# A change to a kernel

A Trainium2 kernel in raw Bass. Each change is traced through the code before it is run; then its result is given, and at the end why.

## The inputs

From the reference program:

~~~python
kernel_name = 'mk_audio_tower_d2_tok_audfeat512_r4_273de5'
~~~

The reference program's inputs, by name, type and shape:

~~~text
x: float32 [32, 250, 64]
L0_tok_W0: float32 [128, 256]
L0_tok_b0: float32 [128]
L0_tok_W1: float32 [128, 512]
L0_tok_b1: float32 [128]
L0_tok_W2: float32 [128, 1024]
L0_tok_b2: float32 [128]
L0_tok_pos: float32 [1, 250, 128]
L0_attn_A_real: float32 [64]
L0_attn_A_imag: float32 [64]
L0_attn_B_mat: float32 [64, 128]
L0_attn_C_mat: float32 [128, 64]
L0_attn_D_vec: float32 [128]
L0_ffn_Wg: float32 [128, 16]
L0_ffn_bg: float32 [16]
L0_ffn_We: float32 [16, 128, 128]
L0_ffn_be: float32 [16, 128]
L1_attn_Wq: float32 [128, 128]
L1_attn_bq: float32 [128]
L1_attn_Wk: float32 [128, 128]
L1_attn_bk: float32 [128]
L1_attn_Wv: float32 [128, 128]
L1_attn_bv: float32 [128]
L1_attn_Wa: float32 [128, 128]
L1_attn_ba: float32 [128]
L1_ffn_switch_w: float32 [16, 128]
L1_ffn_switch_b: float32 [16]
L1_ffn_expert_w: float32 [16, 128, 128]
L1_ffn_expert_b: float32 [16, 128]
~~~

## The kernel

This version passes the check below. Parts that the changes do not touch are left out, as marked.

~~~python
from contextlib import ExitStack
import concourse.bass as bass
from concourse import mybir
ALU = mybir.AluOpType
ACT = mybir.ActivationFunctionType
AX_X = mybir.AxisListType.X
F32 = mybir.dt.float32
BF16 = mybir.dt.bfloat16
I32 = mybir.dt.int32
P = 128
B = 32
S_IN = 250
D_IN = 64
PATCH = 16
L = S_IN - PATCH + 1
BU = 2
W = BU * L
U = B // BU
NTOK = B * L
TAPS = PATCH // 2
XT = S_IN - 1
N_STATE = 64
E = 16
LN_EPS = 1e-5
ATTN_EPS = 1e-6
TILE = 128
TPB = 2
LP = TPB * TILE
NT = BU * TPB
CAP = int(1.2 * NTOK / E)
EM = CAP // P
# ... lines 32 to 35 left out
NSLOT = FILLS * FILL * P
HEAD = U * NT * P - NTOK
ROW = P + 3
RES_BUFS = 4
NOWHERE = 1.0e6
DT = 0.01
DAMP_MIN = 0.0005
LN_EXP = "natural_log_exp_and_others"
# ... lines 44 to 50 stand in the diff
    [(f"level{s}", 32) for s in LEVELS] + [("first_wins", NT * E), ("expert_id", E), ("slot_of", NT), ("token", NT)]
C_OFF = {}
# ... lines 53 to 56 left out
def kernel_body(nc, ins, slots, out):
    ctx = ExitStack()
    with ctx:
        def sb(name, shape, dt=F32):
            return ctx.enter_context(nc.sbuf_tensor(name, shape, dt))
# ... lines 62 to 66 left out
        def const(name):
            a, b = C_OFF[name]
            return cst[:, a:b]
# ... lines 70 to 76 left out
        cols = sb("cols", [P, 16])
# ... lines 78 to 88 left out
        rstd = sb("rstd", [P, W])
# ... lines 90 to 99 left out
        be0 = sb("be0", [E, P])
        gs = sb("gs", [B, 8 * E])
        gT = sb("gT", [E, B])
# ... lines 103 to 106 left out
        wsel = [sb(f"wsel{i}", [P, BU, P]) for i in range(2)]
        ffn = sb("ffn", [P, W])
        wqkav = sb("wqkav", [P, 4, P])
        bv = sb("bv", [P, P])
        u3 = [sb(f"u3{i}", [P, BU, LP]) for i in range(2)]
# ... lines 112 to 115 left out
        qs = [sb(f"qs{i}", [P, BU * LP]) for i in range(2)]
        prod = {n: sb(f"prod{n}", [P, BU * LP // n]) for n in (2, 4, 8, 16, 32, 64)}
        near = sb("near", [P, NT, 32])
# ... lines 119 to 140 stand in the diff
        plain = [sb(f"plain{i}", [P, NT, P]) for i in range(2)]
        empty = sb("empty", [P, FILL, ROW])
# ... lines 143 to 157 left out
        bk = [p[:, i, :] for p in pair for i in range(2)]
        near_ps, far_ps = pair[1], pair[2]
        names = """
# ... lines 161 to 164 left out
            gate_pe gate_dve gate_act pick_ready wsel0 wsel1
            ffn_y ffn_done h2 h2T h2_ready stats3 agg3 log3 rstd3 u3_normed u3T u3_ready
# ... lines 167 to 175 stand in the diff
        names += [f"done{i}" for i in range(RES_BUFS)]
        s = {n: sem(n) for n in names}
        def units(eng, body, depth):
            for u in range(U + depth):
                body(u, u % 2)
        def live(u, k=0):
            return not isinstance(u, int) or 0 <= u - k < U
        def need(eng, name, value):
            if not isinstance(value, int) or value > 0:
                eng.wait_ge(s[name], value)
        def dma_slot(eng, name, u, par):
            each = 16 * (NT if name == "sent" else 2)
            eng.wait_ge(s[f"{name}{par}"], u // 2 * each if isinstance(u, int) else (u - par) * (each // 2))
        def seg(t, u):
            return t[:, bass.ds(u * W + (HEAD if t is h else 0), W)]
        def by_token(u):
            return h[:, bass.ds(u * (NT * P), NT * P)].rearrange("p (m f) -> p m f", m=NT)
        def two(ap):
            return ap.rearrange("p (b t) -> p b t", b=BU)
# ... lines 195 to 202 left out
        def _(sp):
# ... lines 204 to 261 left out
            for par in range(2):
                sp.wait_ge(s[f"sent{par}"], 16 * NT * U // 2)
                sp.wait_ge(s[f"plain_out{par}"], 32 * U // 2)
            sp.wait_ge(s["pads_ready"], PADS)
            for e in range(E):
                sp.dma_start(rows[e], slots[e * CAP:e * CAP + EM * P, :].rearrange("(p m) c -> p m c", m=EM))\
                  .then_inc(s[f"rows_in{e}"], 16)
                if e % 2:
                    for half in range(2):
                        first = (e - 1 + half) * CAP + EM * P
# ... lines 272 to 274 left out
        def _(pool):
            pool.memset(empty[:, :, :], 0.0).then_inc(s["empty_ready"], 1)
            pool.wait_ge(s["empty_ready"], 1)
            pool.memset(empty[:, :, ROW - 1:ROW].bitcast(I32), int(NOWHERE)).then_inc(s["empty_ready"], 1)
            for t in q + k:
                pool.memset(t[:, :, L:LP], 0.0).then_inc(s["pads_ready"], 1)
            for t in a:
                pool.memset(t[:, :, L:LP], 1.0).then_inc(s["pads_ready"], 1)
# ... lines 283 to 285 left out
            pool.memset(cand[:, :, E:E + 1], 0.5).then_inc(s["pads_ready"], 1)
            pool.memset(attn[:, :, :, :], 0.0).then_inc(s["pads_ready"], 1)
            pool.memset(rests[:, :, 0:ROW - 1], 0.0).then_inc(s["pads_ready"], 1)
            pool.memset(rests[:, :, ROW - 1:ROW].bitcast(I32), int(NOWHERE)).then_inc(s["pads_ready"], 1)
            for t in rest_ut:
                pool.memset(t[:, :, :], 0.0).then_inc(s["pads_ready"], 1)
            for t in rest_res:
# ... lines 293 to 307 stand in the diff
            def scatter(e):
                need(pool, "res_ready", e + 1)
                for m in range(EM):
                    pool.indirect_dma_start(
                        out=out, out_offset=bass.IndirectOffsetOnAxis(ap=rows[e][:, m, P + 2:P + 3].bitcast(I32), axis=0),
# ... lines 313 to 320 left out
            for par in range(2):
                pool.wait_ge(s[f"plain_out{par}"], 32 * U // 2)
# ... lines 323 to 332 left out
        def _(pe):
# ... lines 334 to 339 left out
            def conv(u, par, a, b):
                for j in range(a, b):
                    mm = pe.matmul(psH[par][:, 0:W], wconv[:, j, :], xin[par][:, :, 2 * j:2 * j + L],
# ... lines 343 to 345 left out
            def body(u, par):
# ... lines 347 to 365 left out
                if live(v):
                    need(pe, "sq1", v + 1)
                    need(pe, "std1", v)
                    pe.matmul(psV[:, 0:W], const("mean"), sq[:, :], start=True, stop=True).then_inc(s["var1"], 1)
                if live(u):
                    conv(u, par, 4, 6)
                if live(y):
                    need(pe, "sq2_ready", y + 1)
                    need(pe, "std2_ready", y)
                    pe.matmul(psV2[:, 0:W], const("mean"), sq2[:, :], start=True, stop=True).then_inc(s["var2"], 1)
                if live(u):
                    conv(u, par, 6, 7)
                if live(v):
                    need(pe, "u1_ready", v + 1)
                    need(pe, "vin_ready", v)
                    pe.matmul(psB[:, 0:W], ssm_in[:, :], u1[:, :], start=True, stop=True).then_inc(s["bu"], 1)
# ... lines 382 to 388 left out
            pe.wait_ge(s["msum_ready"], U)
            pe.wait_ge(s["h0"], U)
            pe.wait_ge(s["vin_ready"], U)
            pe.wait_ge(s["h1"], U)
            pe.matmul(gps[0:B, 0:E], msum[:, :], wg[:, :], start=True, stop=True).then_inc(s["gate_pe"], 1)
            pe.wait_ge(s["gate_dve"], 2)
            pe.matmul(bk[1][0:E, 0:B], gs[:, 3 * E:4 * E], const("ident")[0:B, 0:B], start=True, stop=True)
            pe.matmul(bk[2][0:1, 0:B], pick_f[:, :], const("ident")[0:B, 0:B], start=True, stop=True)\
# ... lines 397 to 403 stand in the diff
            def near_level(n, b, kk, qq):
                for m in range(TPB):
                    for g in range(4):
                        at = b * LP + m * TILE + 32 * g
                        mm = pe.matmul(near_at(n, b)[32 * g:32 * g + 32, m * 32:m * 32 + 32],
                                       kk[:, at:at + 32], qq[:, at:at + 32], start=True, stop=True)
                return mm
            def far_level(b, kk, qq, size):
                for m in range(b * TPB, b * TPB + TPB):
                    for at in range(0, TILE, 2 * size):
                        c = m * TILE + at
                        mm = pe.matmul(far_ps[at:at + size, 0, c + size:c + 2 * size], kk[:, c:c + size],
                                       qq[:, c + size:c + 2 * size], start=True, stop=True)
                return mm
            def turned(dst, src, m):
                b, second = m // TPB, m % TPB
                n = L - TILE if second else TILE
                c = b * L + second * TILE
                return pe.transpose(dst[0:n, m * P:(m + 1) * P], src[:, c:c + n], const("ident"))
            def body(u, par):
# ... lines 424 to 430 stand in the diff
                    need(pe, "grown", v_ * LV + n)
                    for b in range(BU):
                        if size < 32:
# ... lines 434 to 449 stand in the diff
                    need(pe, "cross_placed", y + 1)
                    need(pe, "v_ready", y + 1)
                    for b in range(BU):
                        pe.matmul(far_ps[:, b, 0:P + 1], attn[:, b, 0, :], v[yp][:, b * TPB, :], start=True, stop=True)
                        pe.matmul(far_ps[:, b, P + 1:2 * P + 2], attn[:, b, 1, :], v[yp][:, b * TPB, :],
                                  start=True, stop=False)
                        mm = pe.matmul(far_ps[:, b, P + 1:2 * P + 2], attn[:, b, 2, :], v[yp][:, b * TPB + 1, :],
                                       start=False, stop=True)
# ... lines 458 to 533 stand in the diff
                    pe.matmul(bk[7][:, 96:96 + NT * E], upper_bf[:, :], oh[:, 0:NT * E], start=True, stop=False,
                              skip_group_check=True)
                    for d in range(1, NT + 1):
# ... lines 537 to 542 stand in the diff
            pe.wait_ge(s["grown"], U * LV)
            for c in range(4):
# ... lines 545 to 551 stand in the diff
                pe.wait_ge(s[f"rows_in{e}"], 16)
                need(pe, "ut_ready", e - 1)
                for m in range(EM):
                    mm = pe.transpose(bk[4 + e % 2][:, m * P:(m + 1) * P], rows[e][:, m, 0:P], const("ident"))
                mm.then_inc(s["rowsT"], 1)
            def expert(e):
                need(pe, "ut_ready", e + 1)
                need(pe, "res_part", e - 1)
                for m in range(EM):
                    mm = pe.matmul(bk[6 + e % 2][:, m * P:(m + 1) * P], ut[e % 2][:, m, :], wexp_c[:, e, :],
                                   start=True, stop=True)
                mm.then_inc(s["expert_y"], 1)
            def turn_rest(t):
                pe.wait_ge(s[f"rest_in{t}"], 32)
                need(pe, "rest_ut_ready", t - 1)
                pe.transpose(bk[t % 2][:, 0:P], rests[:, t, 0:P], const("ident")).then_inc(s["restT"], 1)
            def expert_rest(t):
                need(pe, "rest_ut_ready", t + 1)
                need(pe, "rest_part", t - 1)
                for half in range(2):
                    mm = pe.matmul(bk[2 + t % 2][:, 0:P], rest_ut[t % 2][:, half, :], wexp_c[:, 2 * t + half, :],
                                   start=(half == 0), stop=(half == 1))
                mm.then_inc(s["rest_y"], 1)
# ... lines 575 to 584 left out
        def _(act):
            def body(u, par):
# ... lines 587 to 602 left out
                if live(y):
# ... lines 604 to 608 left out
                    act.activation(rstd2[:, :], std2[:, :], ACT.Exp, scale=-0.5).then_inc(s["rstd2_ready"], 1)
            act.preload_act_table_set("sqrt_and_others")
            act.dma_start(xin[0][:, :, :], ins["x2"][:, 0:BU, :]).then_inc(s["x0"], 16)
            act.dma_start(cols[:, :], ins["cols"]).then_inc(s["cols_in"], 16)
# ... lines 613 to 620 left out
            act.activation(gs[:, 2 * E:3 * E], gs[:, E:2 * E], ACT.Exp).then_inc(s["gate_act"], 1)
            act.wait_ge(s["gate_dve"], 4)
            act.wait_ge(s["pads_ready"], PADS)
            def rstd_of(n, stage, t):
                need(act, f"agg{stage}", n + 1)
                act.activation(t["log"][:, :], t["agg"][:, :, 1], ACT.Ln, bias=eps[:, :]).then_inc(s[f"log{stage}"], 1)
                need(act, f"log{stage}", n + 1)
                act.activation(t["rstd"][:, :], t["log"][:, :], ACT.Exp, scale=-0.5).then_inc(s[f"rstd{stage}"], 1)
            def body(u, par):
                w, v_, y = u - 1, u - 2, u - 3
                wp, yp = 1 - par, 1 - par
                if live(u):
                    need(act, "ffn_y", u + 1)
                    need(act, "h2", u)
                    for b in range(BU):
                        at = bass.ds(u * BU + b, 1)
# ... lines 637 to 645 stand in the diff
                if live(u):
                    need(act, "h2T", u + 1)
                    ht = by_token(u).rearrange("p (b t) f -> p b t f", b=BU)
# ... lines 649 to 669 stand in the diff
                    for g in range(4):
# ... lines 671 to 685 stand in the diff
                        act.copy(attn[lo:lo + n, :, 0:3:2, lo + n:lo + 2 * n],
                                 far_ps[lo:lo + n, 0, :].rearrange("p (b t c) -> p b t c", b=BU, t=TPB)
                                 [:, :, :, lo + n:lo + 2 * n]).then_inc(s["far_placed"], 1)
                    need(act, "lv128", v_ + 1)
                    act.copy(attn[:, :, 1, :], far_ps[:, 1, 0:BU * P].rearrange("p (b c) -> p b c", b=BU))\
                       .then_inc(s["cross_placed"], 1)
                if live(u):
                    need(act, "u3T", u + 1)
                    act.copy(u3[par][:, :, :].rearrange("p b t -> p (b t)"), bk[6]).then_inc(s["u3_ready"], 1)
                if live(y):
# ... lines 696 to 698 left out
                    for m in range(NT):
                        pl = act.activation(plain[yp][:, m, :], pay[yp][:, m, 0:P], ACT.Identity,
                                            scale=r0["gain"][:, m:m + 1], bias=r0["lift"][:, m:m + 1])
                    pl.then_inc(s["plain_ready"], 1)
            units(act, body, 4)
            for c in range(4):
                need(act, "wexp_mm", c + 1)
                act.copy(wexp_c[:, 4 * c:4 * c + 4, :].rearrange("p e f -> p (e f)"), bk[c]).then_inc(s["wexp_ready"], 1)
            def turn_rows(e):
                need(act, "rowsT", e + 1)
                need(act, "expert_y", e - 1)
                act.copy(ut[e % 2][:, :, :].rearrange("p m r -> p (m r)"), bk[4 + e % 2]).then_inc(s["ut_ready"], 1)
# ... lines 711 to 722 left out
        def _(dve):
# ... lines 724 to 730 left out
            def then(ins):
                steps[0] += 1
                ins.then_inc(s["dve_setup"], 1)
                dve.wait_ge(s["dve_setup"], steps[0])
# ... lines 735 to 850 left out
            dve.wait_ge(s["gate_pe"], 1)
            then(stt(g(0), bk[0][0:B, 0:E], 1.0 / L, gate_b[:, :], ALU.mult, ALU.add))
            then(dve.tensor_reduce(g1(0), g(0), AX_X, ALU.max))
            ts(g(1), g(0), g1(0), None, ALU.subtract).then_inc(s["gate_dve"], 1)
# ... lines 855 to 862 left out
            then(tt(g(5), g(4), const("expert_id")[0:B, :], ALU.mult))
            dve.tensor_reduce(pick_f[:, :], g(5), AX_X, ALU.add).then_inc(s["gate_dve"], 1)
            dve.wait_ge(s["gate_pe"], 2)
            dve.tensor_copy(pick[:, :], bk[2][0:1, 0:B]).then_inc(s["pick_ready"], 1)
# ... lines 867 to 876 stand in the diff
                x = ap.rearrange("p (n two c) -> p n two c", two=2, c=size)
                return x[:, :, 0, :], x[:, :, 1, :]
            def route(ap):
                return ap.rearrange("p (m o) -> p m o", o=1).to_broadcast([P, NT, E])
            def per_expert(ap):
                return ap.rearrange("p (o e) -> p o e", o=1).to_broadcast([P, NT, E])
            def body(u, par):
                w, v_, y, z = u - 1, u - 2, u - 3, u - 4
                wp, vp, yp, zp = 1 - par, par, 1 - par, par
                kf = k[vp][:, :, :].rearrange("p b t -> p (b t)")
                af = a[vp][:, :, :].rearrange("p b t -> p (b t)")
                def level(n, size):
                    if not live(v_):
                        return
                    nb = near[:, :, :].rearrange("p (b m) c -> p b m c", b=BU)
                    need(dve, f"lv{size}", v_ * 2 + 2)
                    if size == 1:
                        need(dve, "near_placed", v_ * 4)
                        m = const("diag32").rearrange("p (x o c) -> p x o c", x=1, o=1).to_broadcast([P, BU, TPB, 32])
                        tt(nb, near_both(0), m, ALU.mult)\
                            .then_inc(s["diag_ready"], 1)
                    else:
                        need(dve, "grown", v_ * LV + n)
                    block = af if size == 1 else prod[size][:, :]
                    tl, tr = halves(block, 1)
                    ql, qr = halves(qs[vp][:, :], size)
                    kl, kr = halves(kf, size)
                    if size < 64:
                        tt(prod[2 * size][:, :], tl[:, :, 0], tr[:, :, 0], ALU.mult)
                    else:
                        qr, tl = qr[:, 1::2], tl[:, 1::2]
                        kl, tr = kl[:, 0::2], tr[:, 0::2]
                    shape = [P, BU * LP // size // 2 if size < 64 else BU, size]
                    tt(qr, qr, tl.to_broadcast(shape), ALU.mult)
                    if size == 1:
                        need(dve, "diag_ready", v_ + 1)
                    last = tt(kl, kl, tr.to_broadcast(shape), ALU.mult)
                    if size < 32:
                        m = const(f"level{size}").bitcast(I32).rearrange("p (o c) -> p o c", o=1)
                        m = m.rearrange("p (x o) c -> p x o c", x=1).to_broadcast([P, BU, TPB, 32])
                        last = dve.copy_predicated(nb, m, near_both(n + 1))
                    last.then_inc(s["grown"], 1)
                def stats(name, n, t, src):
                    for m in range(NT):
                        st = dve.bn_stats(t["stats"][:, m, :], src[:, m, :])
                    st.then_inc(s[f"stats{name}"], 1)
                def aggregate(name, t):
# ... lines 924 to 953 stand in the diff
                        dma_slot(dve, "sent", y, yp)
                    old = by_token(y)
                    for m in range(NT):
                        b, t = m // TPB, m % TPB
# ... lines 958 to 1038 stand in the diff
                    need(dve, "a_ready", w + 1)
                    if live(y):
                        need(dve, "lv128", y + 1)
# ... lines 1042 to 1068 stand in the diff
                need(dve, "expert_y", e + 1)
                if e >= RES_BUFS:
# ... lines 1071 to 1096 left out
def kernel(**inputs):
# ... lines 1098 to 1108 left out
    cols = [col(i["L0_tok_b0"]), col(i["L0_tok_b1"]), col(i["L0_tok_b2"]),
            col(np.concatenate([i["L0_attn_A_real"]] * 2)), col(np.concatenate([i["L0_attn_A_imag"]] * 2)),
            col(i["L0_attn_D_vec"]), col(i["L1_attn_bq"]), col(i["L1_attn_bk"]), col(i["L1_attn_ba"])]
    cols = np.concatenate(cols + [z] * (16 - len(cols)), axis=1)
# ... lines 1113 to 1119 left out
        "wswitch": np.ascontiguousarray(i["L1_ffn_switch_w"].T), "bswitch": np.tile(i["L1_ffn_switch_b"], (P, 1)),
# ... lines 1121 to 1126 left out
    args, sent = {}, {}
    for name, a in arrays.items():
        sent[f"in_{name}"] = a
        args[name] = nc.dram_tensor(f"in_{name}", a.shape, _mybir.dt.from_np(a.dtype), kind="ExternalInput").ap()
    slots = nc.dram_tensor("slots", (NSLOT, ROW), F32, kind="Internal").ap()
# ... lines 1132 to 1148 left out
        "token": p[:, None] + tile // TPB * L + tile % TPB * TILE,
# ... lines 1150 to 1154 left out
~~~

## The check

Each version is built for the chip and then run in the instruction-level simulator with its race detector on. The run must end, and the outputs must be finite and agree with the reference within bounds. A version can fail by a data race, a semaphore race, a deadlock, NaN or inf, wrong values, a read of memory that it has not written, or a refusal by the build. The simulator fills memory that was never written with NaN and refuses most reads of bytes that still belong to an earlier tile.

## Change 1, to the kernel above

~~~diff
--- before.py
+++ after.py
@@ -44,7 +44,7 @@
 SIGMOID = "sigmoid_and_others"
 WB_IN = 16 * 9
 PADS = 2 * 4 + 9
-R_STEPS = 11
+R_STEPS = 10
 LV = 7
 LEVELS = [1, 2, 4, 8, 16]
 CONSTS = [("ident", P), ("center", P), ("mean", P), ("ones", P), ("upper", P), ("diag32", 32)] + \
@@ -119,22 +119,21 @@
         attn = sb("attn", [P, BU, 3, P])
         den = sb("den", [P, BU, TPB])
         rden = sb("rden", [P, BU, TPB])
-        u4 = sb("u4", [P, NT * P])
+        h3f = sb("h3f", [P, NT * P])
         h2f = sb("h2f", [P, W])
         u3t = sb("u3t", [P, NT, P])
-        u4t = sb("u4t", [P, NT, P])
         ln = [{n: sb(f"ln{i}_{n}", [P, NT] + w)
                for n, w in (("stats", [6]), ("agg", [2]), ("log", []), ("rstd", []), ("shift", []))}
               for i in (3, 4)]
         wswitch = sb("wswitch", [P, E])
+        wswitch_c = sb("wswitch_c", [P, E])
         bswitch = sb("bswitch", [P, E])
         upper_bf = sb("upper_bf", [P, P], BF16)
         ones_bf = sb("ones_bf", [P, P], BF16)
-        r1 = {n: sb(f"r_{n}", [P, NT, E]) for n in "logit shifted exps first rank ranked".split()}
+        r1 = {n: sb(f"r_{n}", [P, NT, E]) for n in "raw logit shifted exps rank ranked".split()}
         cand = sb("cand", [P, NT, E + 1])
-        turn_dve = sb("turn_dve", [1, 2])
         onehot = sb("onehot", [P, NT, E], BF16)
-        r0 = {n: sb(f"r0_{n}", [P, NT]) for n in "top best total prob rank base over slotf tok scale gain lift".split()}
+        r0 = {n: sb(f"r0_{n}", [P, NT]) for n in "top best total rank base over slotf gain lift".split()}
         slot = [sb(f"slot{i}", [P, NT], I32) for i in range(2)]
         seen = sb("seen", [P, E])
         pay = [sb(f"pay{i}", [P, NT, ROW]) for i in range(2)]
@@ -167,9 +166,9 @@
             q_mm k_mm a_mm v_mm q_ready k_ready a_ready v_ready
             qs_ready lv1 lv2 lv4 lv8 lv16 lv32 lv64 lv128 diag_ready grown near_placed far_placed cross_placed
             av den_ready rden_ready h3
-            stats4 agg4 log4 rstd4 shift4 u4_normed u4T u4_ready logits
-            r_dve r_shifted exps_ready onehot_ready prob_ready ranks ranks_read ranked marked slot_parts
-            slot_ready plain_ready plain_out0 plain_out1 sent0 sent1
+            stats4 agg4 log4 rstd4 shift3 h3T h3T_ready logits
+            r_dve exps_ready onehot_ready base_ready prob_ready ranks ranks_read ranked rank_ready tok_ready
+            slot_parts slot_ready plain_ready plain_out0 plain_out1 sent0 sent1
             wexp_mm wexp_ready rowsT ut_ready expert_y res_part res_ready
             restT rest_ut_ready rest_y rest_part rest_ready rest_done0 rest_done1""".split()
         names += [f"rows_in{e}" for e in range(E)] + [f"rest_in{t}" for t in range(E // 2)]
@@ -293,15 +292,30 @@
                 pool.memset(t[:, :], 0.0).then_inc(s["pads_ready"], 1)
             pool.wait_ge(s["pads_ready"], PADS)
             def body(u, par):
-                y = u - 4
-                yp = par
-                if live(y):
-                    need(pool, "slot_ready", y + 1)
+                z = u - 4
+                zp = par
+                if live(z):
+                    need(pool, "h3", z + 1)
+                    pool.tensor_scalar(pay[zp][:, :, P + 2].bitcast(I32), const("token"), float(z * W), None, ALU.add)\
+                        .then_inc(s["tok_ready"], 1)
+                    need(pool, "rank_ready", z + 1)
+                    need(pool, "base_ready", z + 1)
+                    pool.tensor_scalar(r0["over"][:, :], r0["rank"][:, :], float(CAP), NOWHERE, ALU.is_gt, ALU.mult)
+                    pool.tensor_tensor(r0["slotf"][:, :], r0["rank"][:, :], r0["base"][:, :], ALU.add)\
+                        .then_inc(s["slot_parts"], 1)
+                    need(pool, "slot_parts", z + 1)
+                    if live(z, 2):
+                        dma_slot(pool, "sent", z, zp)
+                    pool.tensor_tensor(slot[zp][:, :], r0["slotf"][:, :], r0["over"][:, :], ALU.add)\
+                        .then_inc(s["slot_ready"], 1)
+                    need(pool, "slot_ready", z + 1)
+                    need(pool, "tok_ready", z + 1)
+                    need(pool, "prob_ready", z + 1)
                     for m in range(NT):
                         pool.indirect_dma_start(
-                            out=slots, out_offset=bass.IndirectOffsetOnAxis(ap=slot[yp][:, m:m + 1], axis=0),
-                            in_=pay[yp][:, m, :], in_offset=None, bounds_check=last_slot, oob_is_err=False)\
-                            .then_inc(s[f"sent{yp}"], 16)
+                            out=slots, out_offset=bass.IndirectOffsetOnAxis(ap=slot[zp][:, m:m + 1], axis=0),
+                            in_=pay[zp][:, m, :], in_offset=None, bounds_check=last_slot, oob_is_err=False)\
+                            .then_inc(s[f"sent{zp}"], 16)
             pool.wait_ge(s["prefilled"], 16 * FILLS)
             last_slot = pool.to_reg(E * CAP - 1)
             units(pool, body, 4)
@@ -397,7 +411,8 @@
               .then_inc(s["gate_pe"], 1)
             pe.wait_ge(s["gate_dve"], 3)
             pe.matmul(bk[3][:, 0:B], const("ones")[0:E, :], gT[:, :], start=True, stop=True)
-            pe.matmul(bk[4][:, 0:B], be0[:, :], gT[:, :], start=True, stop=True).then_inc(s["gate_pe"], 1)
+            pe.matmul(bk[4][:, 0:B], be0[:, :], gT[:, :], start=True, stop=True)
+            pe.matmul(bk[5][:, 0:E], const("center"), wswitch[:, :], start=True, stop=True).then_inc(s["gate_pe"], 1)
             pe.wait_ge(s["gate_dve"], 4)
             pe.wait_ge(s["pads_ready"], PADS)
             pe.wait_ge(s["route_bf"], 2)
@@ -424,7 +439,6 @@
                 w, v_, y = u - 1, u - 2, u - 3
                 wp, vp, yp = 1 - par, par, 1 - par
                 kf = k[vp][:, :, :].rearrange("p b t -> p (b t)")
-                qf = q[vp][:, :, :].rearrange("p b t -> p (b t)")
                 def level(n, size):
                     if not live(v_):
                         return
@@ -434,16 +448,9 @@
                             near_level(n + 1, b, kf, qs[vp]).then_inc(s[f"lv{size}"], 1)
                         else:
                             far_level(b, kf, qs[vp], size).then_inc(s[f"lv{size}"], 1)
-                def projection(i, name):
-                    pe.matmul(two(bk[i % 2][:, 0:W]), wqkav[:, i, :], u3[wp][:, :, 0:L], start=True, stop=True)\
+                def projection(i, bank, name):
+                    pe.matmul(two(bk[bank][:, 0:W]), wqkav[:, i, :], u3[wp][:, :, 0:L], start=True, stop=True)\
                       .then_inc(s[name], 1)
-                if live(v_):
-                    need(pe, "qs_ready", v_ + 1)
-                    need(pe, "k_ready", v_ + 1)
-                    need(pe, "q_ready", v_ + 1)
-                    for b in range(BU):
-                        near_level(0, b, kf, qf)
-                        near_level(1, b, kf, qs[vp]).then_inc(s["lv1"], 1)
                 if live(y):
                     need(pe, "near_placed", y * 4 + 4)
                     need(pe, "far_placed", y * 3 + 3)
@@ -458,76 +465,74 @@
                     mm.then_inc(s["av"], 1)
                 level(1, 2)
                 if live(u):
-                    if isinstance(u, int):
-                        pe.wait_ge(s[f"wsel{par}"], 32 * (u // 2 + 1))
-                    else:
-                        pe.wait_ge(s[f"wsel{par}"], (u - par) * 16 + 32)
-                    need(pe, "a_ready", w)
+                    pe.wait_ge(s[f"wsel{par}"], 32 * (u // 2 + 1))
+                    need(pe, "v_ready", w)
                     for b in range(BU):
                         mm = pe.matmul(bk[0][:, b * L:(b + 1) * L], wsel[par][:, b, :],
                                        u2[:, bass.ds(u * W + b * L, L)], start=True, stop=True)
                     mm.then_inc(s["ffn_y"], 1)
-                if live(w):
-                    if live(u):
-                        need(pe, "ffn_done", u + 1)
-                    else:
-                        need(pe, "a_ready", w)
-                    need(pe, "u3_ready", w + 1)
-                    projection(0, "q_mm")
+                if live(y):
+                    need(pe, "h3", y + 1)
+                    need(pe, "u3_ready", min(u, U))
+                    for m in range(NT):
+                        mm = pe.transpose(bk[6][:, m * P:(m + 1) * P], pay[yp][:, m, 0:P], const("ident"))
+                    mm.then_inc(s["h3T"], 1)
                 level(2, 4)
                 if live(w):
-                    need(pe, "q_ready", w + 1)
-                    projection(2, "a_mm")
+                    need(pe, "u3_ready", w + 1)
+                    need(pe, "k_ready", w)
+                    projection(0, 1, "q_mm")
+                if live(y):
+                    need(pe, "h3T_ready", y + 1)
+                    need(pe, "ranks_read", y)
+                    for m in range(NT):
+                        mm = pe.matmul(bk[7][:, m * E:(m + 1) * E], h3f[:, m * P:(m + 1) * P], wswitch_c[:, :],
+                                       start=True, stop=True)
+                    mm.then_inc(s["logits"], 1)
+                level(3, 8)
                 if live(u):
                     need(pe, "h2", u + 1)
                     need(pe, "u3_ready", u)
                     for m in range(NT):
                         mm = turned(bk[6], h2f, m)
                     mm.then_inc(s["h2T"], 1)
-                level(3, 8)
                 if live(w):
-                    need(pe, "v_ready", w)
-                    projection(1, "k_mm")
-                if live(y):
-                    need(pe, "u4_normed", y + 1)
                     if live(u):
-                        need(pe, "h2_ready", u + 1)
-                    for m in range(NT):
-                        mm = pe.transpose(bk[6][:, m * P:(m + 1) * P], u4t[:, m, :], const("ident"))
-                    mm.then_inc(s["u4T"], 1)
+                        need(pe, "ffn_done", u + 1)
+                    else:
+                        need(pe, "v_ready", w)
+                    projection(2, 0, "a_mm")
                 level(4, 16)
-                if live(y):
-                    need(pe, "u4_ready", y + 1)
-                    need(pe, "ranks_read", y)
-                    for m in range(NT):
-                        mm = pe.matmul(bk[7][:, m * E:(m + 1) * E], u4[:, m * P:(m + 1) * P], wswitch[:, :],
-                                       start=True, stop=True)
-                    mm.then_inc(s["logits"], 1)
+                if live(w):
+                    need(pe, "q_ready", w + 1)
+                    projection(1, 1, "k_mm")
                 if live(v_):
                     need(pe, "far_placed", v_ * 3)
                     need(pe, "h3", v_)
                 level(5, 32)
+                level(6, 64)
                 if live(w):
+                    need(pe, "qs_ready", w + 1)
                     need(pe, "k_ready", w + 1)
-                    for m in range(NT):
-                        mm = pe.matmul(bk[1][:, m * P:(m + 1) * P],
-                                       u3[wp][:, m // TPB, (m % TPB) * TILE:(m % TPB + 1) * TILE], wqkav[:, 3, :],
-                                       start=True, stop=True)
-                    mm.then_inc(s["v_mm"], 1)
-                level(6, 64)
+                    need(pe, "q_ready", w + 1)
+                    kw = k[wp][:, :, :].rearrange("p b t -> p (b t)")
+                    qw = q[wp][:, :, :].rearrange("p b t -> p (b t)")
+                    for b in range(BU):
+                        near_level(0, b, kw, qw)
+                        near_level(1, b, kw, qs[wp]).then_inc(s["lv1"], 1)
                 if live(v_):
                     need(pe, "grown", v_ * LV + 7)
                     for b in range(BU):
                         mm = pe.matmul(far_ps[:, 1, b * P:(b + 1) * P], kf[:, b * LP:b * LP + TILE],
                                        qs[vp][:, b * LP + TILE:(b + 1) * LP], start=True, stop=True)
                     mm.then_inc(s["lv128"], 1)
-                if live(u):
-                    need(pe, "u3_normed", u + 1)
-                    if live(y):
-                        need(pe, "u4_ready", y + 1)
+                if live(w):
+                    need(pe, "a_ready", w + 1)
                     for m in range(NT):
-                        mm = pe.transpose(bk[6][:, m * P:(m + 1) * P], u3t[:, m, :], const("ident"))
-                    mm.then_inc(s["u3T"], 1)
+                        mm = pe.matmul(bk[0][:, m * P:(m + 1) * P],
+                                       u3[wp][:, m // TPB, (m % TPB) * TILE:(m % TPB + 1) * TILE], wqkav[:, 3, :],
+                                       start=True, stop=True)
+                    mm.then_inc(s["v_mm"], 1)
                 if live(y):
                     need(pe, "onehot_ready", y + 1)
                     oh = onehot[:, :, :].rearrange("p m e -> p (m e)")
@@ -537,6 +542,11 @@
                         mm = pe.matmul(bk[7][:, 96 + d * E:96 + (NT + 1) * E], ones_bf[:, :], oh[:, 0:(NT + 1 - d) * E],
                                        start=False, stop=(d == NT), skip_group_check=True)
                     mm.then_inc(s["ranks"], 1)
+                if live(u):
+                    need(pe, "u3_normed", u + 1)
+                    for m in range(NT):
+                        mm = pe.transpose(bk[6][:, m * P:(m + 1) * P], u3t[:, m, :], const("ident"))
+                    mm.then_inc(s["u3T"], 1)
             units(pe, body, 4)
             pe.wait_ge(s["a_ready"], U)
             pe.wait_ge(s["v_ready"], U)
@@ -545,7 +555,7 @@
                 pe.matmul(bk[c], const("center"), wexp[:, 4 * c:4 * c + 4, :].rearrange("p e f -> p (e f)"),
                           start=True, stop=True).then_inc(s["wexp_mm"], 1)
             pe.wait_ge(s["h3"], U)
-            pe.wait_ge(s["u4_ready"], U)
+            pe.wait_ge(s["h3T_ready"], U)
             pe.wait_ge(s["ranks_read"], U)
             pe.wait_ge(s["wexp_ready"], 4)
             def turn_rows(e):
@@ -637,9 +647,12 @@
                         f = act.activation(ffn[:, b * L:(b + 1) * L], bk[0][:, b * L:(b + 1) * L], ACT.Identity,
                                            bias=gbias[:, at], scale=gate[:, at])
                     f.then_inc(s["ffn_done"], 1)
+                if live(y):
+                    need(act, "h3T", y + 1)
+                    act.copy(h3f[:, :], bk[6]).then_inc(s["h3T_ready"], 1)
                 if live(w):
                     need(act, "q_mm", w + 1)
-                    act.activation(q[wp][:, :, 0:L], two(bk[0][:, 0:W]), ACT.Relu, bias=cols[:, 6:7])\
+                    act.activation(q[wp][:, :, 0:L], two(bk[1][:, 0:W]), ACT.Relu, bias=cols[:, 6:7])\
                        .then_inc(s["q_ready"], 1)
                 if live(y):
                     rstd_of(y, 4, ln[1])
@@ -649,21 +662,21 @@
                     hp = bk[6].rearrange("p (b t f) -> p b t f", b=BU, t=TPB)
                     act.copy(ht[:, :, 0, :], hp[:, :, 0, :])
                     act.copy(ht[0:L - TILE, :, 1, :], hp[0:L - TILE, :, 1, :]).then_inc(s["h2_ready"], 1)
-                if live(y):
-                    need(act, "shift4", y + 1)
-                    for m in range(NT):
-                        nm = act.activation(u4t[:, m, :], pay[yp][:, m, 0:P], ACT.Identity,
-                                            scale=ln[1]["rstd"][:, m:m + 1], bias=ln[1]["shift"][:, m:m + 1])
-                    nm.then_inc(s["u4_normed"], 1)
+                act.preload_act_table_set(SIGMOID)
+                if live(w):
+                    need(act, "a_mm", w + 1)
+                    act.activation(a[wp][:, :, 0:L], two(bk[0][:, 0:W]), ACT.Sigmoid, bias=cols[:, 8:9])\
+                       .then_inc(s["a_ready"], 1)
+                act.preload_act_table_set(LN_EXP)
                 if live(w):
                     need(act, "k_mm", w + 1)
                     act.activation(k[wp][:, :, 0:L], two(bk[1][:, 0:W]), ACT.Relu, bias=cols[:, 7:8])\
                        .then_inc(s["k_ready"], 1)
-                if live(y):
-                    need(act, "u4T", y + 1)
-                    act.copy(u4[:, :], bk[6]).then_inc(s["u4_ready"], 1)
                 if live(u):
                     rstd_of(u, 3, ln[0])
+                if live(y):
+                    need(act, "r_dve", y * R_STEPS + 4)
+                    act.activation(r1["exps"][:, :, :], r1["shifted"][:, :, :], ACT.Exp).then_inc(s["exps_ready"], 1)
                 if live(v_):
                     need(act, "av", v_)
                     need(act, "grown", v_ * LV + 5)
@@ -671,15 +684,13 @@
                         act.copy(attn[32 * g:32 * g + 32, :, 0:3:2, 32 * g:32 * g + 32],
                                  near[32 * g:32 * g + 32, :, :].rearrange("p (b t) c -> p b t c", b=BU))\
                            .then_inc(s["near_placed"], 1)
-                act.preload_act_table_set(SIGMOID)
-                if live(w):
-                    need(act, "a_mm", w + 1)
-                    act.activation(a[wp][:, :, 0:L], two(bk[0][:, 0:W]), ACT.Sigmoid, bias=cols[:, 8:9])\
-                       .then_inc(s["a_ready"], 1)
-                act.preload_act_table_set(LN_EXP)
-                if live(y):
-                    need(act, "r_shifted", y + 1)
-                    act.activation(r1["exps"][:, :, :], r1["shifted"][:, :, :], ACT.Exp).then_inc(s["exps_ready"], 1)
+                if live(u):
+                    need(act, "shift3", u + 1)
+                    need(act, "u3T", u)
+                    for m in range(NT):
+                        nm = act.activation(u3t[:, m, :], by_token(u)[:, m, :], ACT.Identity,
+                                            scale=ln[0]["rstd"][:, m:m + 1], bias=ln[0]["shift"][:, m:m + 1])
+                    nm.then_inc(s["u3_normed"], 1)
                 if live(v_):
                     need(act, "lv64", v_ * 2 + 2)
                     for lo, n in ((0, 32), (64, 32), (0, 64)):
@@ -867,10 +878,9 @@
             dve.tensor_copy(gT[:, :], bk[1][0:E, 0:B]).then_inc(s["gate_dve"], 1)
             dve.wait_ge(s["gate_pe"], 3)
             then(dve.tensor_copy(gate[:, :], bk[3][:, 0:B]))
+            dve.tensor_copy(wswitch_c[:, :], bk[5][:, 0:E])
             dve.tensor_copy(gbias[:, :], bk[4][:, 0:B]).then_inc(s["gate_dve"], 1)
             then(dve.memset(seen[:, :], 0.0))
-            then(dve.memset(turn_dve[:, :], 0.0))
-            then(dve.tensor_copy(r0["tok"][:, :], const("token")))
             dve.wait_ge(s["gate_dve"], 4)
             dve.wait_ge(s["pads_ready"], PADS)
             def halves(ap, size):
@@ -924,30 +934,33 @@
                     for m in range(NT):
                         ag = dve.bn_aggr(t["agg"][:, m, :], t["stats"][:, m, :])
                     ag.then_inc(s[f"agg{name}"], 1)
-                def normalise(t, dst, src):
-                    for m in range(NT):
-                        nm = ts(dst[:, m, :], src[:, m, :], t["agg"][:, m, 0:1], t["rstd"][:, m:m + 1],
-                                ALU.subtract, ALU.mult)
-                    return nm
-                def shift(name, n, t):
-                    need(dve, f"rstd{name}", n + 1)
-                    need(dve, f"agg{name}", n + 1)
-                    stt(t["shift"][:, :], t["agg"][:, :, 0], -1.0, t["rstd"][:, :], ALU.mult, ALU.mult)\
-                        .then_inc(s[f"shift{name}"], 1)
                 r = r1
                 def step(ins):
                     ins.then_inc(s["r_dve"], 1)
                 def after(unit, count):
                     need(dve, "r_dve", unit * R_STEPS + count)
                 level(0, 1)
+                if live(z):
+                    need(dve, "ranks", z + 1)
+                    need(dve, "ranks_read", z)
+                    need(dve, "rank_ready", z)
+                    rk = bk[7][:, 96:96 + (NT + 1) * E].rearrange("p (m e) -> p m e", e=E)
+                    step(tt(r["rank"][:, :, :], rk[:, 0:NT, :], per_expert(seen[:, :]), ALU.add))
                 if live(y):
                     need(dve, "av", y + 1)
                     pd = far_ps[:, :, 0:TPB * (P + 1)].rearrange("p b (t f) -> p b t f", t=TPB)
                     ts(den[:, :, :], pd[:, :, :, P], ATTN_EPS, None, ALU.add).then_inc(s["den_ready"], 1)
+                if live(z):
+                    after(z, 10)
+                    tt(seen[:, :], rk[:, NT, :], seen[:, :], ALU.add).then_inc(s["ranks_read"], 1)
+                    tt(r["ranked"][:, :, :], r["rank"][:, :, :], onehot[:, :, :], ALU.mult).then_inc(s["ranked"], 1)
                 if live(y):
                     need(dve, "den_ready", y + 1)
                     dve.reciprocal(rden[:, :, :], den[:, :, :]).then_inc(s["rden_ready"], 1)
-                level(1, 2)
+                if live(z):
+                    need(dve, "ranked", z + 1)
+                    need(dve, "slot_ready", z)
+                    dve.tensor_reduce(r0["rank"][:, :], r["ranked"][:, :, :], AX_X, ALU.add).then_inc(s["rank_ready"], 1)
                 if live(y):
                     need(dve, "rden_ready", y + 1)
                     if live(y, 2):
@@ -958,81 +971,52 @@
                         mx = stt(pay[yp][:, m, 0:P], pd[:, b, t, 0:P], rden[:, b, t:t + 1], old[:, m, :],
                                  ALU.mult, ALU.add)
                     mx.then_inc(s["h3"], 1)
+                level(1, 2)
+                if live(y):
+                    need(dve, "h3", y + 1)
+                    stats(4, y, ln[1], pay[yp][:, :, 0:P])
+                level(2, 4)
                 if live(u):
                     need(dve, "ffn_done", u + 1)
                     need(dve, "h2T", u)
                     tt(h2f[:, :], seg(h, u), ffn[:, :], ALU.add).then_inc(s["h2"], 1)
                 if live(y):
-                    need(dve, "h3", y + 1)
-                    stats(4, y, ln[1], pay[yp][:, :, 0:P])
                     need(dve, "stats4", y + 1)
-                    tt(turn_dve[:, 0:1], turn_dve[:, 1:2], turn_dve[:, 1:2], ALU.add)
                     aggregate(4, ln[1])
-                if live(z):
-                    need(dve, "ranks", z + 1)
-                    need(dve, "ranks_read", z)
-                    rk = bk[7][:, 96:96 + (NT + 1) * E].rearrange("p (m e) -> p m e", e=E)
-                    step(tt(r["rank"][:, :, :], rk[:, 0:NT, :], per_expert(seen[:, :]), ALU.add))
-                level(2, 4)
-                if live(y):
-                    shift(4, y, ln[1])
-                if live(z):
-                    after(z, 10)
-                    tt(seen[:, :], rk[:, NT, :], seen[:, :], ALU.add).then_inc(s["ranks_read"], 1)
-                    tt(r["ranked"][:, :, :], r["rank"][:, :, :], onehot[:, :, :], ALU.mult).then_inc(s["ranked"], 1)
-                if live(z):
-                    need(dve, "ranked", z + 1)
-                    step(dve.tensor_reduce(r0["rank"][:, :], r["ranked"][:, :, :], AX_X, ALU.add))
-                    need(dve, "prob_ready", z + 1)
-                    dve.tensor_copy(pay[zp][:, :, P], r0["scale"][:, :])
-                    dve.tensor_copy(pay[zp][:, :, P + 1], r0["prob"][:, :])
-                    dve.tensor_copy(pay[zp][:, :, P + 2].bitcast(I32), r0["tok"][:, :]).then_inc(s["marked"], 1)
                 level(3, 8)
-                if live(z):
-                    after(z, 11)
-                    ts(r0["over"][:, :], r0["rank"][:, :], float(CAP), NOWHERE, ALU.is_gt, ALU.mult)
-                    tt(r0["slotf"][:, :], r0["rank"][:, :], r0["base"][:, :], ALU.add).then_inc(s["slot_parts"], 1)
-                    need(dve, "marked", z + 1)
-                    ts(r0["tok"][:, :], r0["tok"][:, :], float(W), None, ALU.add)
+                if live(y):
+                    need(dve, "logits", y + 1)
+                    need(dve, "rstd4", y + 1)
+                    step(tt(r["raw"][:, :, :], bk[7][:, 0:NT * E].rearrange("p (m e) -> p m e", m=NT),
+                            route(ln[1]["rstd"][:, :]), ALU.mult))
                 if live(u):
                     need(dve, "h2_ready", u + 1)
                     stats(3, u, ln[0], by_token(u))
-                if live(z):
-                    need(dve, "slot_parts", z + 1)
-                    if live(z, 2):
-                        dma_slot(dve, "sent", z, zp)
-                    tt(slot[zp][:, :], r0["slotf"][:, :], r0["over"][:, :], ALU.add).then_inc(s["slot_ready"], 1)
+                if live(y):
+                    after(y, 1)
+                    step(tt(r["logit"][:, :, :], r["raw"][:, :, :], per_expert(bswitch[:, :]), ALU.add))
+                level(4, 16)
+                if live(y):
+                    after(y, 2)
+                    step(dve.tensor_reduce(r0["top"][:, :], r["logit"][:, :, :], AX_X, ALU.max))
                 if live(u):
                     need(dve, "stats3", u + 1)
-                    tt(turn_dve[:, 0:1], turn_dve[:, 1:2], turn_dve[:, 1:2], ALU.add)
                     aggregate(3, ln[0])
-                level(4, 16)
+                if live(y):
+                    after(y, 3)
+                    need(dve, "exps_ready", y)
+                    step(tt(r["shifted"][:, :, :], r["logit"][:, :, :], route(r0["top"][:, :]), ALU.subtract))
+                    after(y, 4)
+                    step(stt(cand[:, :, 0:E], r["shifted"][:, :, :], 0.0,
+                             const("first_wins").rearrange("p (m e) -> p m e", e=E), ALU.is_equal, ALU.mult))
+                level(5, 32)
                 if live(u):
                     need(dve, "rstd3", u + 1)
                     need(dve, "agg3", u + 1)
-                    need(dve, "u3T", u)
-                    normalise(ln[0], u3t, by_token(u)).then_inc(s["u3_normed"], 1)
-                if live(y):
-                    need(dve, "logits", y + 1)
-                    step(tt(r["logit"][:, :, :], bk[7][:, 0:NT * E].rearrange("p (m e) -> p m e", m=NT),
-                            per_expert(bswitch[:, :]), ALU.add))
-                if live(y):
-                    after(y, 1)
-                    step(dve.tensor_reduce(r0["top"][:, :], r["logit"][:, :, :], AX_X, ALU.max))
-                level(5, 32)
-                if live(y):
-                    after(y, 2)
-                    need(dve, "exps_ready", y)
-                    tt(r["shifted"][:, :, :], r["logit"][:, :, :], route(r0["top"][:, :]), ALU.subtract)\
-                        .then_inc(s["r_shifted"], 1)
-                    step(tt(r["first"][:, :, :], r["logit"][:, :, :], route(r0["top"][:, :]), ALU.is_equal))
-                if live(y):
-                    after(y, 3)
-                    step(tt(cand[:, :, 0:E], r["first"][:, :, :],
-                            const("first_wins").rearrange("p (m e) -> p m e", e=E), ALU.mult))
-                level(6, 64)
-                if live(y):
-                    after(y, 4)
+                    stt(ln[0]["shift"][:, :], ln[0]["agg"][:, :, 0], -1.0, ln[0]["rstd"][:, :], ALU.mult, ALU.mult)\
+                        .then_inc(s["shift3"], 1)
+                if live(y):
+                    after(y, 5)
                     step(dve.tensor_reduce(r0["best"][:, :], cand[:, :, :], AX_X, ALU.max))
                 if live(w):
                     need(dve, "q_ready", w + 1)
@@ -1042,27 +1026,31 @@
                     tt(qs[wp][:, :], q[wp][:, :, :].rearrange("p b t -> p (b t)"),
                        a[wp][:, :, :].rearrange("p b t -> p (b t)"), ALU.mult).then_inc(s["qs_ready"], 1)
                 if live(y):
-                    after(y, 5)
+                    after(y, 6)
                     need(dve, "ranks", y)
                     tt(onehot[:, :, :], cand[:, :, 0:E], route(r0["best"][:, :]), ALU.is_equal)\
                         .then_inc(s["onehot_ready"], 1)
-                    step(stt(r0["base"][:, :], r0["best"][:, :], -float(CAP), const("slot_of"), ALU.mult, ALU.add))
+                    need(dve, "slot_parts", y)
+                    stt(r0["base"][:, :], r0["best"][:, :], -float(CAP), const("slot_of"), ALU.mult, ALU.add)\
+                        .then_inc(s["base_ready"], 1)
+                level(6, 64)
+                if live(y):
+                    need(dve, "exps_ready", y + 1)
+                    step(dve.tensor_reduce(r0["total"][:, :], r["exps"][:, :, :], AX_X, ALU.add))
                 if live(w):
                     need(dve, "v_mm", w + 1)
-                    tt(v[wp][:, :, 0:P], bk[1][:, :].rearrange("p (m f) -> p m f", m=NT),
+                    tt(v[wp][:, :, 0:P], bk[0][:, :].rearrange("p (m f) -> p m f", m=NT),
                        bv[:, :].rearrange("p (o f) -> p o f", o=1).to_broadcast([P, NT, P]), ALU.add)\
                         .then_inc(s["v_ready"], 1)
                 if live(y):
-                    need(dve, "exps_ready", y + 1)
-                    step(dve.tensor_reduce(r0["total"][:, :], r["exps"][:, :, :], AX_X, ALU.add))
                     after(y, 7)
+                    step(dve.reciprocal(pay[yp][:, :, P + 1], r0["total"][:, :]))
+                    after(y, 8)
+                    step(tt(pay[yp][:, :, P], ln[1]["rstd"][:, :], pay[yp][:, :, P + 1], ALU.mult))
+                    after(y, 9)
                     need(dve, "plain_ready", y)
-                    step(dve.reciprocal(r0["prob"][:, :], r0["total"][:, :]))
-                    after(y, 8)
-                    step(tt(r0["scale"][:, :], ln[1]["rstd"][:, :], r0["prob"][:, :], ALU.mult))
-                    tt(r0["lift"][:, :], ln[1]["shift"][:, :], r0["prob"][:, :], ALU.mult)
-                    after(y, 9)
-                    ts(r0["gain"][:, :], r0["scale"][:, :], 1.0, None, ALU.add).then_inc(s["prob_ready"], 1)
+                    stt(r0["lift"][:, :], ln[1]["agg"][:, :, 0], -1.0, pay[yp][:, :, P], ALU.mult, ALU.mult)
+                    ts(r0["gain"][:, :], pay[yp][:, :, P], 1.0, None, ALU.add).then_inc(s["prob_ready"], 1)
             units(dve, body, 4)
             def finish(e):
                 buf = res[e % RES_BUFS]
~~~

### Trace

1. Hunks in order.
 - R_STEPS goes from 11 to 10.
 - SBUF: `u4`, `u4t`, `turn_dve`, r1 `first`, r0 `prob`/`tok`/`scale` go; `h3f`, `wswitch_c`, r1 `raw` come. Growth is negative.
 - Semaphores: `shift3 h3T h3T_ready base_ready rank_ready tok_ready` come; `shift4 u4_normed u4T u4_ready r_shifted marked` go.
 - Pool takes over token, `over`, `slotf`, `slot`.
 - PE setup adds a matmul into `bk[5]` from `wswitch`.
 - PE loop: `lv1` moves one iteration earlier (unit w); q and k use `bk[1]`; ffn, a and v use `bk[0]`; h3 is transposed raw into `bk[6]`; logits use `wswitch_c`.
 - ACT: `h3f` copy, sigmoid moved, `u3t` normalised here, exps gated by `r_dve`.
 - DVE: setup copy of `wswitch_c`; the loop is reordered.

2. Does the step count equal R_STEPS? For unit y: raw 1, logit 2, top 3, shifted 4, cand 5, best 6, total 7, reciprocal 8, scale 9; one iteration later `rank` as z is 10. That is ten, and z's step precedes the next y's step 1 on DVE. `after(z, 10)`, `after(y, 5)` for best, `after(y, 6)` for onehot and `after(y, 9)` for gain all name the right producer. ACT's `y * R_STEPS + 4` is shifted. The counts agree.

3. Algebra. `center` times `wswitch` gives centred weights, so h3ᵀ·`wswitch_c` times `rstd` equals normalised h3 times `wswitch`. `lift` = -mean·(rstd·prob), the old shift·prob. `shifted == 0` replaces `logit == top`. Token: const plus `float(z * W)` replaces the running sum; `units` uses a Python range, so z is an int. Only rounding differs.

4. Setup matmul. Output is `bk[5][:, 0:E]`, and `gate_pe` still reaches 3, now after it. DVE copies it before the `gbias` increment of `gate_dve` to 4, which PE awaits. Is `wswitch` loaded by then, and is bank 5 free? PE waits for `msum_ready`, `h0`, `vin_ready` and `h1` at U; the load wait is not among the printed lines. Between the gate and the old first use, the printed PE waits name no input DMA of `wswitch`, so a direct load wait, if there is one, would stand in the unprinted earlier lines. This point is not fully shown.

5. Bank 0. `ffn_y(u)` needs `v_ready` w; at u=1 that is 0, yet ffn(0) read the bank. PE at u=0 has already passed `need(pe, "h2", u + 1)` for h2T, and DVE's h2(0) waited for `ffn_done` 1, so it is ordered. `a_mm` waits for `ffn_done` u+1, or at u=U for `v_ready` w. `v_mm` waits for `a_ready` w+1. Bank 1: `q_mm` waits for `k_ready` w, `k_mm` for `q_ready` w+1. No overlap.

6. Bank 6. h3T(y) waits for `u3_ready` min(u,U), the copy of unit u-1. h2T(u) follows the logits, which waited for `h3T_ready` y+1. u3T(u) waits for `u3_normed`, reached through h2_ready, stats3, agg3, rstd3, shift3. At u=U+1 only h3T uses the bank, and the prior logits wait covers it.

7. Bank 7. Logits(y) wait for `ranks_read` y, which DVE sends after `after(z, 10)` for z=y-1, on the `seen` read itself. Ranks(y) wait for `onehot_ready`, after raw read the logits.

8. Near banks 2 and 3: can `lv1(w)` overwrite levels of v_ still being read? PE's level(5,32) has waited for `grown` v_*7+5 and level(6,64) for +6; the last DVE near read is in level(4,16), the fifth growth. Those reads are done. Operands: PE waits for `qs_ready`, `k_ready`, `q_ready` at w+1. DVE's in-place update at level 0 next iteration waits for `lv1` v_*2+2.

9. Far banks 4 and 5: PE waits for `h3` v_ before level(5,32), so pd of y is read; av(y) waits for `far_placed` and `cross_placed`.

10. SBUF reuse. `a[wp]` is rewritten after `a_mm(w)`; unit w-2's last reader is level 0 at u-1, already behind PE's `grown` waits. `k[wp]`: `k_mm(w)` follows lv128 of w-2 on PE, where MATMULs complete in program order as the Trainium skill's TensorE page states. `u3t` has `need(act, "u3T", u)`. `h3f(y)` is written after h3T(y), behind logits(y-1). `shifted` waits for `exps_ready` y.

11. Pool data. `rank` is rewritten after `slot_ready` z, `base` after `slot_parts` y, both Pool readers of the previous unit. Token column P+2 is written after `h3` z+1, and DVE's h3 waited for `sent` of that parity, so the earlier scatter is done. The scatter waits for `slot_ready`, `tok_ready`, `prob_ready`; gain's increment lies behind steps 8 and 9, which write P+1 and P. Do Pool cores lag one another? Consumers read the same partitions, and `slot_parts` and `slot_ready` are awaited besides. Operands are SBUF only, as the Trainium skill demands of GpSimd. The int32 output takes exact small integers; 1e6 also fits.

12. `pay` reuse: h3(y+2) follows DVE's `plain_ready` wait of iteration y+1, value y+1, so ACT's plain(y) is done. gain and lift also wait for `plain_ready` y. `ln[1]` rstd(y+1) needs agg4(y+1), later on DVE than scale(y).

13. Deadlock, middle trip, cross waits:
 - DVE level 0 uses lv1 of the previous trip; z's ranks came in the previous trip.
 - PE av, level 2, ffn_y; ACT ffn; PE h3T after DVE h3; ACT h3f, q; PE logits.
 - DVE level 2 then h2; PE level 8 needs DVE level 2, then h2T; ACT rstd4 needs agg4, ahead of DVE level 3.
 - DVE raw, stats3; PE a_mm, lv16; DVE level 4; ACT a, k, rstd3 after agg3; exps after shifted.
 - PE lv32, lv64 with DVE level 5; shift3 after rstd3; qs; PE lv1(w); DVE level 6; lv128, v_mm; DVE v; ranks; u3T after ACT's u3t.
 Every wait points backwards. Trip u=0 has only u live; at U+3 only z=U-1 is live, and its ranks came at U+2.

14. Tail. `wexp` into banks 0 to 3 follows `a_ready` and `v_ready` at U; k of the last unit was awaited by lv1. `h3T_ready` and `ranks_read` at U free banks 6 and 7. Removed names do not occur in the printed remaining lines; unprinted ones are not judged.

15. No fault was found. The riskiest new access is `lv1(w)` written an iteration early into the near banks, closed by `need(pe, "grown", v_ * LV + n)` at level 5. The residual doubt is the unprinted load wait for `wswitch` and the bank 5 reader at setup, plus routing near ties. The forecast is a pass.

Verdict before the run: it passes the check (chance of passing: 80 in 100).

### Result

The version was refused by the build.

~~~text
AssertionError: tensor_tensor on nc.gpsimd: an integer add needs in0, in1 and out of one dtype, got dt.float32, dt.float32 and dt.int32 (neuron-cc: NCC_EBIR028 "Integer TensorTensor operation add requires matching dtypes for all operands"); convert first, or use nc.vector.tensor_tensor
  line 273, in kernel_body: @block.gpsimd
  line 321, in _: units(pool, body, 4)
  line 179, in units: body(u, u % 2)
  line 309, in body: pool.tensor_tensor(slot[zp][:, :], r0["slotf"][:, :], r0["over"][:, :], ALU.add)\
~~~

## Trying a fix

The message refuses the Pool add into `slot[zp]`: its inputs `r0["slotf"]` and `r0["over"]` are float32, its output is int32, and an add of two tensors into an int32 output on this engine needs one dtype throughout. The change set this off by moving the sum from `tt(slot[zp]...)` on the Vector engine to `pool.tensor_tensor`. Step 11 accepted the int32 output for its small values, but the dtype rule does not depend on values. A repair has to add in float32 and convert afterwards, with a wait between. `tensor_scalar` from float32 to int32 suits: the token line, earlier in the same body, was built in that form. Counting `slot_parts` twice per unit orders the extra step without a new semaphore and keeps the work on Pool.

~~~diff
--- before.py
+++ after.py
@@ -304,8 +304,11 @@
                     pool.tensor_tensor(r0["slotf"][:, :], r0["rank"][:, :], r0["base"][:, :], ALU.add)\
                         .then_inc(s["slot_parts"], 1)
-                    need(pool, "slot_parts", z + 1)
+                    need(pool, "slot_parts", 2 * z + 1)
+                    pool.tensor_tensor(r0["slotf"][:, :], r0["slotf"][:, :], r0["over"][:, :], ALU.add)\
+                        .then_inc(s["slot_parts"], 1)
+                    need(pool, "slot_parts", 2 * z + 2)
                     if live(z, 2):
                         dma_slot(pool, "sent", z, zp)
-                    pool.tensor_tensor(slot[zp][:, :], r0["slotf"][:, :], r0["over"][:, :], ALU.add)\
+                    pool.tensor_scalar(slot[zp][:, :], r0["slotf"][:, :], 0.0, None, ALU.add)\
                         .then_inc(s["slot_ready"], 1)
                     need(pool, "slot_ready", z + 1)
@@ -1031,5 +1034,5 @@
                     tt(onehot[:, :, :], cand[:, :, 0:E], route(r0["best"][:, :]), ALU.is_equal)\
                         .then_inc(s["onehot_ready"], 1)
-                    need(dve, "slot_parts", y)
+                    need(dve, "slot_parts", 2 * y)
                     stt(r0["base"][:, :], r0["best"][:, :], -float(CAP), const("slot_of"), ALU.mult, ALU.add)\
                         .then_inc(s["base_ready"], 1)
~~~

The mixed-dtype `tensor_tensor` is gone: both remaining adds of two tensors on Pool are all float32, and the conversion has the form of the token line. The counts 2z+1 and 2z+2 on Pool and 2y on the Vector engine match two increments per unit. No storage or semaphore is added. The remaining risk is a race or build fault that this early refusal hid, since the rest of the reordered kernel has not yet run. Chance of passing: 73 in 100.

The patched version passed the check.

The run confirms that float32 adds followed by a `tensor_scalar` conversion build and pass; the patched version was not run on a chip. The patch cures the refusal and keeps the slot work on Pool, at the price of one more instruction and wait per unit. `2 * y` asks one increment more than `base` needs: its last reader is the first add. No run tested that hunk alone. "A repair has to add in float32 and convert afterwards, with a wait between" was too strict: the message also offers converting first, or keeping the add on the Vector engine, and no run tried the patch without that wait.

## Why change 1 failed

The rule is the build's, for an add of two tensors on `nc.gpsimd`. The Trainium skill's GPSIMD page gives the neighbouring fact: with both inputs and the output of one 32-bit integer dtype the add is an exact integer add, while the ordinary elementwise path computes in fp32. Before the change the engine was the protection: the sum ran on DVE, whose `tt(slot[zp][:, :], ...)` took these dtypes.

On a chip. The build refuses this version, so no program exists and nothing reaches a chip.

The trace in hindsight. Step 11 met the faulty line and passed it. It wrote "Operands are SBUF only, as the Trainium skill demands of GpSimd. The int32 output takes exact small integers; 1e6 also fits." That tested memory space and value range, and assumed without checking that an fp32 add on Pool may write int32, as the DVE form did. Step 1's "Pool takes over token, `over`, `slotf`, `slot`" marked the move of engine, yet no step set the three dtypes side by side.

The printed declarations show them: `r0` tiles through `sb(name, shape, dt=F32)`, `slot` with `I32`. The GPSIMD page's condition that both inputs and the output be one 32-bit integer dtype was reason to ask what a mixed add does there.

Step 15's riskiest access, `lv1(w)`, and its remaining doubts about the `wswitch` load, bank 5 and routing near ties were not what failed; the patched version keeps those lines.

To carry over. When a `tensor_tensor` add is put on Pool, write down the dtypes of both inputs and the output: if the output is int32, the builder wants all three equal. Where they differ, convert with a separate one-input instruction, before the add or, as here, after an fp32 add, or leave the add on the Vector engine.
